# A change to a kernel

A Trainium2 kernel in raw Bass. Each change is traced through the code before it is run; then its result is given, and at the end why.

## The inputs

From the reference program:

~~~python
kernel_name = 'mk_vit_tower_d2_tok_img4096_r4_d197e6'
~~~

The reference program's inputs, by name, type and shape:

~~~text
x: float32 [32, 64, 64, 2]
L0_tok_A_abslog: float32 [64, 64]
L0_tok_A_phase: float32 [64, 64]
L0_attn_Wq: float32 [1024, 1024]
L0_attn_Wk: float32 [1024, 1024]
L0_attn_Wv: float32 [1024, 1024]
L0_attn_Wo: float32 [1024, 1024]
L0_ffn_w_idx: int32 [1024, 1024]
L0_ffn_absmax: float32 [16384]
L0_ffn_bias: float32 [1024]
L1_attn_W_in: float32 [4096, 1024]
L1_attn_conv_w: float32 [2048, 4]
L1_attn_conv_b: float32 [2048]
L1_attn_Wx: float32 [96, 2048]
L1_attn_dt_ln_w: float32 [64]
L1_attn_b_ln_w: float32 [16]
L1_attn_c_ln_w: float32 [16]
L1_attn_Wdt: float32 [2048, 64]
L1_attn_dt_bias: float32 [2048]
L1_attn_A: float32 [2048, 16]
L1_attn_D_param: float32 [2048]
L1_attn_W_out: float32 [1024, 2048]
L1_ffn_W_base: float32 [1024, 1024]
L1_ffn_b_base: float32 [1024]
L1_ffn_W_router: float32 [8, 1024]
L1_ffn_A: float32 [8, 16, 1024]
L1_ffn_B: float32 [8, 1024, 16]
~~~

## The kernel

This version passes the check below. Parts that the changes do not touch are left out, as marked.

~~~python
from contextlib import ExitStack
import numpy as np
import concourse.bass as bass
from concourse import mybir
F32 = mybir.dt.float32
F32R = mybir.dt.float32r
BF16 = mybir.dt.bfloat16
I32 = mybir.dt.int32
ALU = mybir.AluOpType
ACT = mybir.ActivationFunctionType
AXX = mybir.AxisListType.X
P = 128
NSEQ, S, E = 32, 64, 1024
NMODE = 64
KC = E // P
NB = 8
NBLK = NSEQ // NB
T = NB * S
DI = 2048
DC = DI // P
NST, RDT, TAPS = 16, 64, 4
PRM = RDT + 2 * NST
# ... lines 23 to 29 left out
QKV0, WO0, FFN0, WIN0, GATE0, WOUT0, LA0, LB0, BASE0, NSTRIP = 0, 24, 32, 40, 56, 72, 88, 89, 90, 98
RAW = 2
SPL = 4
AHEAD = 3
# ... lines 34 to 120 left out
class Own:
    def __init__(self, eng, sem, start=0):
        self.eng, self.sem, self.start, self.n = eng, sem, start, 0
    def link(self, ins):
        self.n += 1
        ins.then_inc(self.sem, 1)
        self.eng.wait_ge(self.sem, self.start + self.n)
def tower(nc, ins, out, nblk=NBLK, stop=9):
    with ExitStack() as ctx:
        def sem(name):
            return ctx.enter_context(nc.semaphore(name))
        def sb(name, shape, dt=F32, c=ctx):
            return c.enter_context(nc.sbuf_tensor("sb_" + name, shape, dt))
# ... lines 134 to 141 left out
        bias = sb("bias", [P, KC, 2])
        lnw = sb("lnw", [P, 1])
        def C(name, a=0, n=None):
            c0, w = CCOL[name]
            return cst[:, c0 + a:c0 + (w if n is None else a + n)]
        with ExitStack() as c:
# ... lines 148 to 162 left out
            with ExitStack() as c2:
                etab = sb("etab", [P, S, 32], F32, c2)
                etabs = sb("etabs", [P, S, 12], F32, c2)
                wrk = sb("wrk", [P, 2, S, 32], F32, c2)
                xin = sb("xin", [P, 2, S, NSEQ], F32, c2)
            with ExitStack() as c2:
                low = sb("low", [P, 2, FG, 4, 32], F32, c2)
                low_im = sb("low_im", [P, FG, 4, 32], F32, c2)
                high_ = sb("high", [P, 2, 2, FG, NBLK, KC, NB], F32, c2)
        xs = sb("xs", [P, T])
        hs = xs
        with ExitStack() as c:
            cb_lo = sb("cb_lo", [P, 2, NB, 4, S], F32, c)
        h = sb("h", [P, KC, T])
        raw = sb("raw", [P, RAW, KC, P])
        wh = sb("wh", [P, SPL, KC, P], F32R)
        wl = sb("wl", [P, SPL, KC, P], F32R)
        u = sb("u", [P, DC, T])
        with ExitStack() as c:
            ah = sb("ah", [P, KC, T], F32R, c)
            al = sb("al", [P, KC, T], F32R, c)
            xc = sb("xc", [P, KC, T], F32, c)
            xh = sb("xh", [P, KC, T], F32R, c)
            xl = sb("xl", [P, KC, T], F32R, c)
            rstd = sb("rstd", [P, T], F32, c)
            rcos = sb("rcos", [P, NB, S], F32, c)
            rsin = sb("rsin", [P, NB, S], F32, c)
            with ExitStack() as c2:
                qc = sb("qc", [P, T], F32, c2)
                qs = sb("qs", [P, T], F32, c2)
                kc = sb("kc", [P, T], F32, c2)
                ks = sb("ks", [P, T], F32, c2)
                vf = sb("vf", [P, T], F32, c2)
                vT = sb("vT", [P, T], F32, c2)
                sm = sb("sm", [P, NB, S], F32, c2)
                pT = sb("pT", [P, T], F32, c2)
# ... lines 199 to 208 stand in the diff
            wT = sb("wT", [P, T], F32, c)
# ... lines 210 to 215 stand in the diff
            xsh = sb("xsh", [P, T], F32R, c)
            xsl = sb("xsl", [P, T], F32R, c)
            pick = sb("pick", [P, NST, P], F32R, c)
        with ExitStack() as c:
            cb_hi = sb("cb_hi", [P, 2, NB, 4, S], F32, c)
            dgB = sb("dgB", [P, XT, NQ, 2, 4, 32], F32, c)
            wst = sb("wst", [P, RING, NB, 4, S], F32, c)
            twin = sb("twin", [P, 2, T], F32, c)
            gin = sb("gin", [P, 2, T], F32, c)
            dA = sb("dA", [P, RING, NB, 4, S], F32, c)
# ... lines 226 to 231 left out
        with ExitStack() as c:
# ... lines 233 to 235 left out
        psg = ctx.enter_context(nc.psum_tensor("psg", [P, 4, 512], F32))
        psx = ctx.enter_context(nc.psum_tensor("psx", [P, 4, 512], F32))
# ... lines 238 to 246 left out
        s_h0 = sem("s_h0")
# ... lines 248 to 253 left out
        s_diag, s_keep = sem("s_diag"), sem("s_keep")
        s_dqa = [sem(f"s_dqa{n}") for n in range(2)]
        s_raw = [sem(f"s_raw{n}") for n in range(RAW)]
        s_wh, s_wl, s_strip = sem("s_wh"), sem("s_wl"), sem("s_strip")
# ... lines 258 to 260 left out
        s_mean, s_xc, s_sq, s_squ = sem("s_mean"), sem("s_xc"), sem("s_sq"), sem("s_squ")
# ... lines 262 to 272 left out
        s_prm, s_prms, s_prmA, s_xs = sem("s_prm"), sem("s_prms"), sem("s_prmA"), sem("s_xs")
# ... lines 274 to 280 left out
        s_own = {n: sem(f"s_own_{n}") for n in ("norm", "soft", "conv", "scale", "prm", "sp", "y", "route")}
# ... lines 282 to 287 left out
        s_rout, s_w16, s_wTm, s_wT, s_hw, s_hwh, s_hwl = (sem(n) for n in (
# ... lines 289 to 293 left out
        CR_STRIP, CR_WL, CR_UPD, CR_CONV, CR_U, CR_GT = 1, 2, 4, 4, 2, 4
# ... lines 295 to 303 left out
        def slot(b, i):
            return (b * NSTRIP + i) % SPL
# ... lines 306 to 320 left out
        def _(sp):
# ... lines 322 to 333 left out
            for dst, src in ((wxT[:, :, :], ins["wx"]),
                             (a_sb[:, :], ins["a"]), (wr[:, :, :], ins["wr"]), (conv[:, :, :], ins["conv"]),
                             (bias[:, :, :], ins["bias"]), (lnw[0:PRM, :], ins["lnw"])):
# ... lines 337 to 349 left out
            def strips(b, i0, n4, src, s0):
                with loop(sp, n4) as jj:
                    for q in range(4):
                        i = i0 + q
                        sp.wait_ge(s_wl, b * NSTRIP + jj * 4 + (i - RAW) + 1 + CR_WL)
                        sp.dma_start(raw[:, i % RAW, :, :].rearrange("p k c -> p (k c)"), src[jj * 4 + (s0 + q)]
                                     ).then_inc(s_raw[i % RAW], 16)
            def first_strips(b, i0=0, i1=4):
                for i in range(i0, i1):
                    sp.wait_ge(s_wl, b * NSTRIP + i - RAW + 1 + CR_WL)
                    sp.dma_start(raw[:, i % RAW, :, :].rearrange("p k c -> p (k c)"), ins["w"][i]
                                 ).then_inc(s_raw[i % RAW], 16)
            for b in range(nblk):
                if stop >= 2:
                    if b == 0:
# ... lines 365 to 373 stand in the diff
                    strips(b, FFN0, 2, w_ffn, 0)
                if stop >= 4:
                    strips(b, WIN0, 4, ins["w"], WIN0 - KC)
                    sp.wait_ge(s_upd, b * UPDS + 16 + CR_UPD)
# ... lines 378 to 382 left out
                    for i in range(WOUT0, WOUT0 + 4):
                        sp.wait_ge(s_wl, b * NSTRIP + i - RAW + 1 + CR_WL)
# ... lines 385 to 396 left out
                            sp.wait_ge(s_dm, b * DC + m + 1 + CR_DM)
                            sp.dma_start(wdt[:, q, :], ins["wdt"][m + 2]).then_inc(s_wdt[q], 16)
                    sp.wait_ge(s_p, b * DC * G + DC * G)
                    settle(sp)
# ... lines 401 to 406 stand in the diff
                    for i in range(LA0, NSTRIP):
                        sp.wait_ge(s_wl, b * NSTRIP + i - RAW + 1 + CR_WL)
                        sp.dma_start(raw[:, i % RAW, :, :].rearrange("p k c -> p (k c)"), ins["w"][i - KC]
                                     ).then_inc(s_raw[i % RAW], 16)
                if b + 1 < nblk:
                    first_strips(b + 1)
# ... lines 413 to 420 left out
        def _(pool):
            pool.sem_inc(s_out, 16)
            def split(b, i0, jj=0):
                i = b * NSTRIP + jj * 4 + i0
                pool.wait_ge(s_wh, i + 1)
                pool.tensor_tensor(rest(b, i0), raw[:, i0 % RAW, :, :],
                                   high(b, i0).bitcast(F32), ALU.subtract).then_inc(s_wl, 1)
            def splits(b, i0, i1):
                for i in range(i0, i1):
                    split(b, i)
            def split_loop(b, i0, n4):
                with loop(pool, n4) as jj:
                    for q in range(4):
                        split(b, i0 + q, jj)
            pool.sem_inc(s_wl, CR_WL)
# ... lines 436 to 461 left out
        def _(act):
            A = act.activation
            act.sem_inc(s_strip, CR_STRIP)
# ... lines 465 to 474 left out
            def masks(i):
# ... lines 476 to 481 left out
                for j in range(BY_ACT[i]):
# ... lines 483 to 485 left out
                    A(away[:, at % 2, :, :], dqf[:, q, :, :], ACT.Abs, bias=C("minus", BY_DVE[i] + j, 1)).then_inc(s_away, 1)
# ... lines 487 to 489 left out
                    A(mka[:, at % RING_ACT, :, :], away[:, at % 2, :, :], ACT.Relu, bias=C("one"), scale=-1.0).then_inc(s_mka, 1)
            def copies(g):
                for n in range(4 * g, 4 * g + 4):
                    act.wait_ge(s_filt, n + 1)
                    A(hT[:, :, :, :, 2 * n:2 * n + 2].rearrange("p b k c e -> p (b k c) e"),
                      psg[:, n % 4, :].rearrange("p (e x) -> p x e", e=2), ACT.Copy).then_inc(s_hT, 1)
# ... lines 496 to 498 left out
            A(tab[:, 0, :, :], tab[:, 0, :, :], ACT.Sin, bias=0.0).then_inc(s_tabA, 1)
            masks(2)
            act.wait_ge(s_tab, TAB_SIN[1])
            A(tab[:, 1, :, :], tab[:, 1, :, :], ACT.Sin, bias=0.0).then_inc(s_tabA, 1)
            masks(3)
            act.wait_ge(s_tab, TAB_SIN[2])
            A(tabs[:, :, :, :], tabs[:, :, :, :], ACT.Sin, bias=0.0).then_inc(s_tabA, 1)
# ... lines 506 to 509 left out
            A(etab[:, :, :], etab[:, :, :], ACT.Exp).then_inc(s_tabA, 1)
            A(etabs[:, :, :], etabs[:, :, :], ACT.Exp).then_inc(s_tabA, 1)
            A(gco[:, 2, :], mode[:, 0, :], ACT.Exp).then_inc(s_tabA, 1)
# ... lines 513 to 518 left out
            def split(b, i0, jj=0):
                act.wait_ge(s_raw[i0 % RAW], 16 * (b * (NSTRIP // RAW) + strip_use(i0, jj, RAW) + 1))
                if b or i0 >= SPL:
                    act.wait_ge(s_strip, strip_done(b, jj * 4 + (i0 - SPL)))
                A(high(b, i0), raw[:, i0 % RAW, :, :], ACT.Copy).then_inc(s_wh, 1)
            def norm(b, L):
                for k in range(KC):
                    act.wait_ge(s_xc, b * LNU + L * KC + k + 1)
# ... lines 527 to 535 stand in the diff
                own = Own(act, s_act, b * U_ACT + min(L, 3) + L // 3)
                own.link(A(tA[:, :], psx[:, 1, :], ACT.Ln, bias=C("eps_ln")))
                A(tB[:, :], tA[:, :], ACT.Exp, scale=-0.5).then_inc(s_r0, 1)
            def mean_copy(b):
                act.wait_ge(s_fm, b + 1)
                A(tA[:, :], psx[:, 0, :], ACT.Copy).then_inc(s_fmc, 1)
            U_ACT = 4 + 1
            act.wait_ge(s_cst, 16 * 6)
            for b in range(nblk):
                act.preload_act_table_set(LN_EXP)
# ... lines 546 to 554 stand in the diff
                            A(sm[:, :, :], sm[:, :, :], ACT.Exp, scale=0.125).then_inc(s_exp, 1)
                        if j < KC:
                            split(b, 3 * j + 3)
                        if j >= 1:
# ... lines 559 to 561 left out
                            A(pT[:, :], psg[:, 3, :], ACT.Copy).then_inc(s_ptc, 1)
                        if j < KC:
                            split(b, 3 * j + 4)
                        if j >= 1:
                            act.wait_ge(s_ao, b * KC + j)
                            if b == 0 and j == 1:
                                act.wait_ge(s_keep, 32)
                            A(ah[:, j - 1, :], ao[:, :, :].rearrange("p b s -> p (b s)"), ACT.Copy).then_inc(s_ah, 1)
                        if j < KC:
                            split(b, 3 * j + 5)
# ... lines 572 to 574 left out
                            A(vf[:, :], psg[:, 2, :], ACT.Copy).then_inc(s_v, 1)
                    with loop(act, 2) as jj:
                        for q in range(4):
                            if stop >= 3:
                                split(b, WO0 + AHEAD + q, jj)
                            elif q < 1:
                                pass
                    if stop == 2:
                        for i in range(WO0 + AHEAD, FFN0):
                            split(b, i)
                if stop >= 3:
                    norm(b, 1)
                    if stop >= 4:
                        with loop(act, 2) as jj:
                            for q in range(4):
                                split(b, FFN0 + AHEAD + q, jj)
                    else:
                        for i in range(FFN0 + AHEAD, WIN0):
# ... lines 593 to 598 stand in the diff
                            split(b, WIN0 + AHEAD + q, jj)
                            act.wait_ge(s_conv, b * DC + m + 1 + CR_CONV)
                            A(u[:, bass.ds(m, 1), :].rearrange("p o t -> p (o t)"),
                              cv[:, q % 2, :, :].rearrange("p b s -> p (b s)"), ACT.Silu,
                              bias=conv[:, bass.ds(m, 1), TAPS:TAPS + 1].rearrange("p o t -> p (o t)")).then_inc(s_u, 1)
                    def soft(m):
                        x = psg[:, 2, :]
# ... lines 606 to 609 left out
                        A(spt[:, 0, :], x, ACT.Abs, bias=dt_bias).then_inc(s_sp, 1)
                        A(dlt[:, m % 2, :], x, ACT.Relu, bias=dt_bias).then_inc(s_sp, 1)
                        act.wait_ge(s_sp, at + 2)
                        A(x, spt[:, 0, :], ACT.Exp, scale=-1.0).then_inc(s_sp, 1)
                        act.wait_ge(s_sp, at + 3)
                        A(spt[:, 1, :], x, ACT.Identity, bias=C("one")).then_inc(s_sp1, 1)
                        act.wait_ge(s_sp1, b * DC + m + 1)
                        A(spt[:, 0, :], spt[:, 1, :], ACT.Ln).then_inc(s_sp2, 1)
                    def settled(m):
                        act.wait_ge(s_dlt, b * DC + m + 1 + CR_DLT)
                        A(dlt[:, m % 2, :], psg[:, 2, :], ACT.Copy).then_inc(s_dlc, 1)
                    def transposed(m):
# ... lines 622 to 624 left out
                        A(duT[:, m % 2, :], psg[:, 3, :], ACT.Copy).then_inc(s_duT, 1)
                    def diagonal(m):
                        act.wait_ge(s_y, b * DC + m - 1 + CR_Y)
                        A(dgD[:, m % 2, :], C("ident"), ACT.Copy, scale=conv[:, m, TAPS + 2:TAPS + 3]).then_inc(s_dgD, 1)
                    def parts(m):
# ... lines 630 to 632 left out
                        for r in range(2):
                            ins_ = A(twin[:, r, :], psg[:, r, :], ACT.Copy)
                        ins_.then_inc(s_part, 1)
                    def decay(m, k):
# ... lines 637 to 639 left out
                        for n in range(4):
                            ins_ = A(dA[:, (m * NQ + k) % RING, :, n, 1:S], dlt[:, m % 2, :].rearrange("p (b s) -> p b s", b=NB)[:, :, 1:S],
                                     ACT.Exp, scale=a_sb[:, m * NST + 4 * k + n:m * NST + 4 * k + n + 1])
                        ins_.then_inc(s_dA, 1)
                    def prm_square():
                        act.wait_ge(s_prm, 2 * b + 1)
                        A(sq[0:PRM, 0, :], psx[0:PRM, 0, :], ACT.Square).then_inc(s_prms, 1)
# ... lines 647 to 654 stand in the diff
                    def spread_even(k):
                        act.wait_ge(s_hst, 16 * b + 16)
                        for n in (4 * k, 4 * k + 2):
                            act.wait_ge(s_bcm, b * NST + n + 1)
                            A((cb_lo, cb_hi)[n // 8][:, n // 4 % 2, :, n % 4, :],
                              psx[:, n % 4, :].rearrange("p (b s) -> p b s", b=NB), ACT.Copy).then_inc(s_bc[0], 1)
                    for m in range(DC):
                        split(b, GATE0 + AHEAD + m)
                        act.wait_ge(s_gr, b * DC + m + 1)
                        act.wait_ge(s_gst[m % 2], b * 16 * (DC // 2) + m // 2 * 16 + 16)
                        A(gt[:, m % 2, :], psg[:, m % 2, :], ACT.Silu).then_inc(s_gt, 1)
# ... lines 666 to 668 left out
                        if m == 0:
                            A(pick[0:PRM, :, :], C("ident", RDT + NST, NST)[0:PRM, :].unsqueeze(2).to_broadcast([PRM, NST, P]),
# ... lines 671 to 703 left out
                            transposed(m + 1)
                            decay(m + 1, 1)
                            diagonal(m + 1)
                    parts(DC - 1)
# ... lines 708 to 728 stand in the diff
            mm = pe.matmul
            pe.wait_ge(s_mode, 80)
            pe.wait_ge(s_diag, 16)
            def dequant(i):
# ... lines 733 to 735 left out
                def codes(n, mask, first, last):
                    for part in range(PART0[n], PART0[n + 1]):
                        for r in range(2):
                            ins_ = mm(psx[64 * r:64 * r + 64, q, :], dg[:, part, :].bitcast(BF16), mask[:, r, :],
# ... lines 740 to 749 left out
            def filters(g):
                pe.wait_ge(s_px, g + 1)
                for n in range(FG // 2):
# ... lines 753 to 755 left out
                    for e in range(2):
                        for part in range(2):
                            ins_ = mm(psg[:, at % 4, 256 * e:256 * e + 256], low[:, g % 2, 2 * n + e, :, :].rearrange("p a b -> p (a b)"),
# ... lines 759 to 762 left out
                dequant(i)
            for g in range(S // FG):
                filters(g)
                for i in LATE[g]:
# ... lines 767 to 773 stand in the diff
                for w_, x_ in ((wh, X), (wl, X), (wh, Xl)):
                    for k in range(KC):
# ... lines 776 to 781 stand in the diff
            def normed(b, L):
                return (lambda k: pe.wait_ge(s_xh, b * LNU + L * KC + k + 1),
                        lambda k: pe.wait_ge(s_xl, b * LNU + L * KC + k + 1))
            def over_tiles(bank, weights, x, k):
                for c in range(4):
                    ins_ = mm(psx[32 * c:32 * c + 32, bank, :], weights(k + c), x(k + c), start=(k == 0), stop=(k == 4))
                return ins_
# ... lines 789 to 795 stand in the diff
            def pair_of(b, i0, banks, X, Xl, ready):
                def highs(k):
                    ready[0](k)
                    for s in range(2):
                        for n, w_ in enumerate((wh, wl)):
                            mm(psg[:, banks[s], :], w_[:, slot(b, i0 + s), k, :], X[:, k, :], start=(k == 0 and n == 0), stop=False)
                def lows(s, ks):
                    for k in ks:
                        ready[1](k)
                        ins_ = mm(psg[:, banks[s], :], wh[:, slot(b, i0 + s), k, :], Xl[:, k, :], start=False, stop=(k == KC - 1))
                        if k == KC - 1:
                            ins_.then_inc(s_strip, 1)
                for s in range(2):
                    pe.wait_ge(s_wl, b * NSTRIP + i0 + s + 1 + CR_WL)
                return highs, lows
            def strip_pair(b, i0, banks, X, Xl, ready, L):
                highs, lows = pair_of(b, i0, banks, X, Xl, ready)
# ... lines 813 to 819 left out
            def strip_over_two(b, i0, jj, bank, X, Xl, ready):
                for s in range(2):
                    pe.wait_ge(s_wl, b * NSTRIP + jj * 4 + i0 + s + 1 + CR_WL)
                    for k in range(KC):
                        ready[0](k + KC * s)
                        for n, w_ in enumerate((wh, wl)):
                            mm(psg[:, bank, :], w_[:, slot(b, i0 + s), k, :], X[:, k + KC * s, :],
                               start=(k == 0 and n == 0 and s == 0), stop=False)
                for s in range(2):
# ... lines 829 to 832 left out
                    ins_.then_inc(s_strip, 1)
# ... lines 834 to 839 left out
                    ins_ = over_tiles(0, lambda n: C("over32"), lambda n: block_in(b, n), k)
                ins_.then_inc(s_fm, 1)
            def mean_fold(b):
                pe.wait_ge(s_fmc, b + 1)
                mm(psx[:, 0, :], C("mean"), tA[:, :], start=True, stop=True).then_inc(s_mean, 1)
            def norm(b, L):
                pe.wait_ge(s_hs, (3 * b + L) * (KC + 1))
                mm(psx[:, 0, :], C("mean"), hs[:, :], start=True, stop=True).then_inc(s_mean, 1)
            def upd(b, n):
                pe.wait_ge(s_upd, b * UPDS + n + CR_UPD)
# ... lines 850 to 857 left out
            for b in range(nblk):
                if stop >= 2:
# ... lines 860 to 862 left out
                    def turned(j):
                        pe.wait_ge(s_prob, b * KC + j)
                        for t in range(4):
                            ins_ = pe.transpose(psg[:, 3, t * P:(t + 1) * P],
                                                sm[:, 2 * t:2 * t + 2, :].rearrange("p b s -> p (b s)"), C("ident"))
                        ins_.then_inc(s_ptm, 1)
                    def weighted(j):
                        pe.wait_ge(s_ptc, b * KC + j)
                        settle(pe)
                        for par in range(2):
                            for bb in range(par, NB, 2):
                                for e in range(2):
                                    r0 = 64 * par
                                    ins_ = mm(psx[64 * e:64 * e + 64, 2 + par, bb * S:(bb + 1) * S],
                                              vf[r0:r0 + 64, (bb // 2) * P + 64 * e:(bb // 2) * P + 64 * e + 64],
                                              pT[r0:r0 + 64, (bb // 2) * P + 64 * e:(bb // 2) * P + 64 * e + 64],
                                              start=True, stop=True)
                        ins_.then_inc(s_pv, 1)
                    def logits(j):
# ... lines 882 to 885 left out
                        for e in range(2):
                            for bb in range(NB):
                                r0 = 64 * e
                                ins_ = mm(psx[r0:r0 + 64, 2 + e, bb * S:(bb + 1) * S],
                                          qc[r0:r0 + 64, bb * S:(bb + 1) * S], kc[r0:r0 + 64, bb * S:(bb + 1) * S],
                                          start=True, stop=True)
                        ins_.then_inc(s_logit, 1)
                    def values(j):
                        pe.wait_ge(s_vT, b * KC + j + 1)
                        for t in range(T // P):
                            ins_ = pe.transpose(psg[:, 2, t * P:(t + 1) * P], vT[:, t * P:(t + 1) * P], C("ident"))
                        ins_.then_inc(s_vtm, 1)
                    if b >= 1:
                        upd(b - 1, 24 + 7)
                    strip_pair(b, 0, (0, 1), xh, xl, normed(b, 0), 0)
                    strip(b, 2, 0, 2, xh, xl)
                    pe.wait_ge(s_qk, b * 16 + 1)
                    strip(b, 3, 0, 0, xh, xl)
                    logits(0)
                    values(0)
                    for j in range(1, KC):
# ... lines 907 to 918 stand in the diff
                                                                   lambda k: pe.wait_ge(s_al, b * KC + k + 1)))
                    for k in range(KC - 1):
                        highs(k)
                    turned(KC)
                    for s in range(2):
                        lows(s, range(3))
                    weighted(KC)
# ... lines 926 to 931 left out
                if stop >= 3:
                    norm(b, 1)
                    out_loop(b, FFN0, 1, xh, xl, normed(b, 1), 1)
                if stop >= 4:
                    norm(b, 2)
                    for m in range(DC):
                        if m == 0:
                            pe.wait_ge(s_conv, b * DC + 1 - 3 + CR_CONV)
                            strip_pair(b, WIN0, (0, 1), xh, xl, normed(b, 2), 2)
                        if m >= 2:
                            pe.wait_ge(s_conv, b * DC + m - 3 + CR_CONV)
                            strip(b, WIN0 + m, 0, m % 4, xh, xl)
                    def tokens(a, i):
                        return a.rearrange("p (j t e) -> p j t e", j=2, e=2)[:, i // 2, :, i % 2]
                    def delta(m):
# ... lines 947 to 951 left out
                        mm(psg[:, 2, :], wdt[:, m % 2, :], xs[0:RDT, :], start=True, stop=True).then_inc(s_dm, 1)
# ... lines 953 to 961 left out
                    def drives(m, g):
# ... lines 963 to 966 left out
                        for e in range(2):
                            i = 2 * j + e
                            for r in range(2):
                                r0 = 64 * r
# ... lines 971 to 974 left out
                    def sums(m, k, half):
# ... lines 976 to 980 left out
                        for c in range(2):
                            for r in range(2):
                                r0 = 64 * r
# ... lines 984 to 1006 left out
                    def prm_means():
                        pe.wait_ge(s_prms, b + 1)
                        mm(psx[0:PRM, 1, :], C("rms", 0, PRM)[0:PRM, :], sq[0:PRM, 0, :], start=True, stop=True).then_inc(s_prm, 1)
# ... lines 1010 to 1015 left out
                    def c_rows(k):
                        if k == 0:
                            pe.wait_ge(s_pick, b + 1)
                        for n in range(4 * k, 4 * k + 4):
# ... lines 1020 to 1022 left out
                            mm(psx[:, n % 4, :], pick[0:PRM, n, :], xsl[0:PRM, :], start=False, stop=True).then_inc(s_bcm, 1)
# ... lines 1024 to 1061 left out
                    with loop(pe, 4) as jj:
                        for q in range(2):
                            upd(b, 16 + jj * 2 + q - 1)
                            if q == 0:
                                strip_over_two(b, WOUT0, jj, 0, yh, yl,
                                           (lambda k: pe.wait_ge(s_yh, b * DC + k + 1),
                                            lambda k: pe.wait_ge(s_yl, b * DC + k + 1)))
                            else:
                                strip(b, WOUT0 + 2, jj, q, yh, yl, True, False)
# ... lines 1071 to 1081 stand in the diff
                        ins_ = over_tiles(2, lambda n: wr[:, n, :], lambda n: xc[:, n, :], k)
                    ins_.then_inc(s_rout, 1)
                    for k in range(KC):
                        pe.wait_ge(s_xl, b * LNU + 3 * KC + k + 1)
                        if k == 4:
                            variance(b, 3)
                        ins_ = mm(psg[:, 3, :], wh[:, slot(b, LA0), k, :], xl[:, k, :], start=False, stop=(k == KC - 1))
                    ins_.then_inc(s_strip, 1)
                    def base(m):
                        upd(b, 24 + max(m - 3, 0))
                        strip(b, BASE0 + m, 0, m % 4, xh, xl, True, False)
                    def lora(m):
# ... lines 1094 to 1121 stand in the diff
        def _(v):
            tt, ts, stt = v.tensor_tensor, v.tensor_scalar, v.scalar_tensor_tensor
            v.sem_inc(s_dm, CR_DM)
            v.sem_inc(s_u, CR_U)
# ... lines 1126 to 1134 left out
            own = Own(v, s_tab)
            reg, reg2 = wrk[:, 0, :, :], wrk[:, 1, :, :]
            ph = mode[:, 1, :]
            def masks(i):
# ... lines 1139 to 1142 left out
                for j in range(BY_DVE[i]):
# ... lines 1144 to 1146 left out
                    ts(mkd[:, at % RING_DVE, :, :], dqf[:, q, :, :], C("code", j, 1), None, ALU.is_equal).then_inc(s_mkd, 1)
            def weights(i):
# ... lines 1149 to 1153 left out
                tt(dqw[:, q, :], psx[:, q, :], dqa[:, q, :], ALU.mult).then_inc(s_dq, 1)
            def reduce_turns(dst, ang, tmp, cols):
# ... lines 1156 to 1222 left out
            for e in range(2):
# ... lines 1224 to 1227 left out
                own.link(stt(g2, gim, C("gmix", 4 * e + 3, 1), g2, ALU.mult, ALU.add))
# ... lines 1229 to 1232 left out
            for e in range(2):
# ... lines 1234 to 1236 left out
                own.link(tt(coef[:, e, :, :], coef[:, e, :, :], x, ALU.add))
            masks(7)
            def powers(g):
# ... lines 1240 to 1245 left out
                for e in range(2):
                    for blk in range(NBLK):
                        tt(high_[:, g % 2, e, :, blk, :, :],
                           coef[:, e, a:z, blk * NB:(blk + 1) * NB].unsqueeze(2).to_broadcast([P, FG, KC, NB]),
                           tabs[:, e, a:z, 4:12].unsqueeze(3).to_broadcast([P, FG, KC, NB]), ALU.mult)
# ... lines 1251 to 1254 left out
                tt(low[:, g % 2, :, :, :], low[:, g % 2, :, :, :], low_im[:, :, :, :], ALU.add).then_inc(s_px, 1)
            powers(0)
            masks(8)
            for g in range(S // FG):
                if g + 1 < S // FG:
                    powers(g + 1)
                for i in LATE[g]:
# ... lines 1262 to 1272 stand in the diff
            def norm(b, L):
                def low(k):
                    v.wait_ge(s_xh, b * LNU + L * KC + k + 1)
                    tt(xl[:, k, :], xc[:, k, :], xh[:, k, :].bitcast(F32), ALU.subtract).then_inc(s_xl, 1)
# ... lines 1277 to 1279 left out
                else:
# ... lines 1281 to 1283 left out
                    for k in range(KC):
                        centre(b, L, k)
                        if k >= 2:
                            low(k - 2)
# ... lines 1288 to 1294 stand in the diff
                    own.link(tt(rcos[:, :, :], over_b("cos"), r, ALU.mult))
                    own.link(tt(rsin[:, :, :], over_b("sin"), r, ALU.mult))
            def scaled(b, at, x):
                Own(v, s_own["scale"], b * SCALES + at).link(tt(x, x, rstd[:, :], ALU.mult))
# ... lines 1299 to 1303 left out
            def add_to_sum(b, L, m):
                v.wait_ge(s_upd, b * UPDS + (L - 1) * 8 + m + 1 + CR_UPD)
                v.wait_ge(s_hs, (3 * b + L - 1) * (KC + 1) + m + 1)
                tt(hs[:, :], hs[:, :], hk(m), ALU.add).then_inc(s_hs, 1)
            def add_loop(b, i0, which, L=None):
                if L is not None:
                    start_sum(b, L)
                for m in range(KC):
                    if True:
# ... lines 1313 to 1315 left out
                        else:
                            v.wait_ge(s_strip, strip_done(b, m + i0))
                        if which is None:
                            if m == 0 and b >= 1:
                                v.wait_ge(s_out, 16 * b + 16)
                            tt(h[:, m, :], block_in(b, m), psg[:, q, :], ALU.add).then_inc(s_upd, 1)
                        else:
                            scaled(b, m + 2 + which * KC, psg[:, q, :])
                            stt(hk(m), psg[:, q, :], bias[:, m, which:which + 1],
                                hk(m), ALU.add, ALU.add).then_inc(s_upd, 1)
# ... lines 1326 to 1333 left out
            for b in range(nblk):
                if stop >= 2:
                    norm(b, 0)
                    for j in range(KC + 1):
# ... lines 1338 to 1355 left out
                        if j < KC:
                            for t, (xcos, xsin) in enumerate(((qc, qs), (kc, ks))):
                                v.wait_ge(s_strip, strip_done(b, 3 * j + t))
# ... lines 1359 to 1364 left out
                            for t, xsin in enumerate((qs, ks)):
# ... lines 1366 to 1368 left out
                                v.stream_shuffle(psx[:, t, :], xsin[:, :], [n ^ 1 for n in range(32)]).then_inc(s_perm, 1)
# ... lines 1370 to 1377 left out
                        if j < KC:
                            for t, xcos in enumerate((qc, kc)):
                                v.wait_ge(s_qk, b * 16 + 2 * j + 1 + t)
                                v.wait_ge(s_perm, b * 16 + 2 * j + 1 + t)
                                tt(xcos[:, :], xcos[:, :], psx[:, t, :], ALU.add).then_inc(s_rot, 1)
                        if j >= 1:
                            v.wait_ge(s_ah, b * KC + j)
                            v.wait_ge(s_ao, b * KC + j)
                            if b == 0 and j == 1:
                                v.wait_ge(s_keep, 32)
                            tt(al[:, j - 1, :], ao[:, :, :].rearrange("p b s -> p (b s)"), ah[:, j - 1, :].bitcast(F32),
                               ALU.subtract).then_inc(s_al, 1)
                        if j < KC:
                            v.wait_ge(s_strip, strip_done(b, 3 * j + 2))
                            if j >= 1:
                                v.wait_ge(s_vtm, b * KC + j)
                            tt(vT[:, :], psg[:, 2, :], rstd[:, :], ALU.mult).then_inc(s_vT, 1)
# ... lines 1395 to 1399 left out
                if stop >= 4:
                    v.wait_ge(s_upd, b * UPDS + 16 + CR_UPD)
                    norm(b, 2)
                    with loop(v, DC // 4) as jj:
                        for q in range(4):
# ... lines 1405 to 1410 left out
                            v.wait_ge(s_strip, strip_done(b, m + WIN0))
# ... lines 1412 to 1414 left out
                            for d in (1, 2, 3):
                                ins_ = stt(y[:, :, d:S], x[:, :, 0:S - d], tap(3 - d), y[:, :, d:S], ALU.mult, ALU.add)
# ... lines 1417 to 1419 left out
                    def soft_sum(m):
                        x = psg[:, 2, :]
                        own = Own(v, s_own["sp"], b * 3 * DC + m * 3)
                        v.wait_ge(s_sp1, b * DC + m + 1)
                        own.link(stt(x, spt[:, 1, :], 1.0, x, ALU.subtract, ALU.subtract))
                        own.link(tt(x, dlt[:, m % 2, :], x, ALU.subtract))
                    def drive_sum(m):
                        x = psg[:, 2, :]
                        own = Own(v, s_own["sp"], b * 3 * DC + m * 3 + 2)
# ... lines 1429 to 1431 left out
                        own.link(tt(x, spt[:, 0, :], x, ALU.add))
                        tt(du[:, :], x, u[:, m, :], ALU.mult).then_inc(s_dlt, 1)
                    def gated(m):
                        v.wait_ge(s_fin, b * DC + m + 1)
                        v.wait_ge(s_gin[m % 2], 16 * (b * (DC // 2) + m // 2 + 1))
                        tt(u[:, m, :], psg[:, 2, :], gin[:, m % 2, :], ALU.mult).then_inc(s_y, 1)
                    def scan(m, g):
# ... lines 1439 to 1445 left out
                        v.tensor_tensor_scan(wst[:, x, 4 * j:4 * j + 4, :, :].rearrange("p b n s -> p (b n s)"),
                                             dA[:, x, 4 * j:4 * j + 4, :, :].rearrange("p b n s -> p (b n s)"),
                                             psx[:, 2 * j:2 * j + 2, :].rearrange("p a t -> p (a t)"), 0.0,
                                             ALU.mult, ALU.add).then_inc(s_scan, 1)
# ... lines 1450 to 1456 stand in the diff
                        tt(xsl[0:PRM, :], xs[0:PRM, :], xsh[0:PRM, :].bitcast(F32), ALU.subtract).then_inc(s_xsl, 1)
                    def diagonals():
                        v.wait_ge(s_bt, b + 1)
                        for i in range(XT):
                            for e in range(2):
                                ins_ = tt(dgB[:, i, :, e, :, :],
                                          psg[:, 3, i * PRM + RDT:i * PRM + RDT + NST].rearrange("p (k n) -> p k n", n=4)
                                          .unsqueeze(3).to_broadcast([P, NQ, 4, 32]),
                                          C("token", 32 * e, 32).unsqueeze(1).unsqueeze(1).to_broadcast([P, NQ, 4, 32]), ALU.mult)
                        ins_.then_inc(s_dgB, 1)
                    def spread_odd(k):
                        v.wait_ge(s_hst, 16 * b + 16)
                        for n in (4 * k + 1, 4 * k + 3):
                            v.wait_ge(s_bcm, b * NST + n + 1)
                            v.tensor_copy((cb_lo, cb_hi)[n // 8][:, n // 4 % 2, :, n % 4, :],
                                          psx[:, n % 4, :].rearrange("p (b s) -> p b s", b=NB)).then_inc(s_bc[1], 1)
                    for m in range(DC):
                        v.wait_ge(s_strip, strip_done(b, m + GATE0))
                        tt(psg[:, m % 2, :], psg[:, m % 2, :], rstd[:, :], ALU.mult).then_inc(s_gr, 1)
# ... lines 1476 to 1501 left out
                    with loop(v, 4) as jj:
                        for q in range(2):
                            m = jj * 2 + q
                            v.wait_ge(s_strip, strip_done(b, m * 2 + 1 + WOUT0))
                            tt(hk(m), hk(m), psg[:, q, :], ALU.add).then_inc(s_upd, 1)
                            add_to_sum(b, 3, m)
                if stop >= 5:
# ... lines 1509 to 1519 left out
                    tt(tB[:, :], psx[:, 2, :], rstd[:, :], ALU.mult).then_inc(s_lg, 1)
# ... lines 1521 to 1543 left out
                    v.wait_ge(s_strip, strip_done(b, LA0))
                    tt(wT[:, :], wT[:, :], psg[:, 3, :], ALU.mult).then_inc(s_hw, 1)
                    v.wait_ge(s_hw, b + 1)
# ... lines 1547 to 1595 left out
~~~

## The check

Each version is built for the chip and then run in the instruction-level simulator with its race detector on. The run must end, and the outputs must be finite and agree with the reference within bounds. A version can fail by a data race, a semaphore race, a deadlock, NaN or inf, wrong values, a read of memory that it has not written, or a refusal by the build. The simulator fills memory that was never written with NaN and refuses most reads of bytes that still belong to an earlier tile. The race detector takes semaphore waits and drains, with what follows from them, as order. Queue order serves between TensorE's matmuls and transposes, except in the row-tile case below; on another engine it does not order a compute instruction's write after an earlier compute instruction's read, whatever the distance. It also counts as data races, when nothing orders them, two engines on one PSUM bank and 32-partition quadrant, reads included; two matmuls from different row tiles of one tiling mode into one bank and quadrant; and two Pool instructions in which different Q7 cores both read or both write the same 16 partitions, the cores being counted from each operand's start partition. A wait on an engine's compute instruction covers its earlier compute instructions. Most reads of SBUF or PSUM bytes last written under another tensor's name are refused, padding included.

## Change 1, to the kernel above

~~~diff
--- before.py
+++ after.py
@@ -199,10 +199,8 @@
                 ao = sb("ao", [P, NB, S], F32, c2)
                 smx = sb("smx", [P, 2, NB], F32, c2)
             with ExitStack() as c2:
-                sq = sb("sq", [P, 4, T], F32, c2)
+                sq = sb("sq", [P, KC, T], F32, c2)
                 tA = sb("tA", [P, T], F32, c2)
-                tB = sb("tB", [P, T], F32, c2)
-                cv = sb("cv", [P, 2, NB, S], F32, c2)
                 rt = sb("rt", [P, 8, 32], F32, c2)
         with ExitStack() as c:
             lb = [sb(f"lb{n}", [P, KC, P], F32R, c) for n in range(2)]
@@ -210,6 +208,10 @@
             w16 = sb("w16", [P, T // P, P], F32, c)
             hwh = sb("hwh", [P, T], F32R, c)
             hwl = sb("hwl", [P, T], F32R, c)
+        with ExitStack() as c:
+            sb("over_x_and_w", [P, 3 * KC + 4, T], F32, c)
+            tB = sb("tB", [P, T], F32, c)
+            cv = sb("cv", [P, 2, NB, S], F32, c)
         with ExitStack() as c:
             sb("over_a", [P, 2 * KC, T], F32, c)
             gt = sb("gt", [P, 2, T], F32, c)
@@ -365,9 +367,8 @@
                         first_strips(0, 0, 2)
                         for n in (2, 3, 1):
                             sp.dma_start(h0[n], hT[:, n, :, :, :].rearrange("p k b s -> p k (b s)")).then_inc(s_keep if n > 1 else s_h0, 16)
-                        first_strips(0, 2, 4)
-                        sp.wait_ge(s_h0, 16)
-                        sp.wait_ge(s_keep, 32)
+                            if n > 1:
+                                first_strips(0, n, n + 1)
                     strips(b, QKV0 + 4, 5, ins["w"], 4)
                     strips(b, WO0, 2, ins["w"], WO0)
                 if stop >= 3:
@@ -401,6 +402,9 @@
                     sp.dma_start(h[:, :, :], h0[b]).then_inc(s_hld, 16)
                     strips(b, WOUT0 + 4, 3, ins["w"], WOUT0 + 4 - KC)
                     if b + 1 < nblk:
+                        if b == 0:
+                            sp.wait_ge(s_h0, 16)
+                            sp.wait_ge(s_keep, 32)
                         sp.wait_ge(s_yl, (b + 1) * DC)
                         sp.dma_start(u[:, 0:KC, :], h0[b + 1]).then_inc(s_h, 16)
                 if stop >= 5:
@@ -527,9 +531,7 @@
                     if L == 0 and b >= 1:
                         act.wait_ge(s_xfree, b)
                     A(xh[:, k, :], xc[:, k, :], ACT.Copy).then_inc(s_xh, 1)
-                    if k == 4:
-                        act.wait_ge(s_squ, 8 * b + 2 * L + 1)
-                    A(sq[:, k % 4, :], xc[:, k, :], ACT.Square).then_inc(s_sq, 1)
+                    A(sq[:, k, :], xc[:, k, :], ACT.Square).then_inc(s_sq, 1)
                 act.wait_ge(s_squ, 8 * b + 2 * L + 2)
                 A(tA[:, :], psx[:, 1, :], ACT.Copy).then_inc(s_sqc, 1)
                 act.wait_ge(s_var, 4 * b + L + 1)
@@ -546,9 +548,11 @@
                 if stop >= 2:
                     if b == 0:
                         mean_copy(0)
-                    for i in range(AHEAD):
+                    for i in range(AHEAD if b else 2):
                         split(b, i)
                     norm(b, 0)
+                    if b == 0:
+                        split(b, 2)
                     for j in range(KC + 1):
                         if j >= 1:
                             act.wait_ge(s_ein, b * KC + j)
@@ -593,6 +597,8 @@
                             split(b, i)
                 if stop >= 4:
                     norm(b, 2)
+                    if b == 0:
+                        act.wait_ge(s_h0, 16)
                     with loop(act, DC // 4) as jj:
                         for q in range(4):
                             m = jj * 4 + q
@@ -647,8 +653,8 @@
                     def prm_root():
                         act.wait_ge(s_prm, 2 * b + 2)
                         own = Own(act, s_act, b * U_ACT + 3)
-                        own.link(A(tA[0:PRM, :], psx[0:PRM, 1, :], ACT.Ln, bias=C("eps_rms")[0:PRM, :]))
-                        A(tB[0:PRM, :], tA[0:PRM, :], ACT.Exp, scale=-0.5).then_inc(s_prmA, 1)
+                        own.link(A(tB[0:PRM, :], psx[0:PRM, 1, :], ACT.Ln, bias=C("eps_rms")[0:PRM, :]))
+                        A(tB[0:PRM, :], tB[0:PRM, :], ACT.Exp, scale=-0.5).then_inc(s_prmA, 1)
                     def prm_high():
                         act.wait_ge(s_xs, b + 1)
                         A(xsh[0:PRM, :], xs[0:PRM, :], ACT.Copy).then_inc(s_xsh, 1)
@@ -708,21 +714,22 @@
                     act.wait_ge(s_y, (b + 1) * DC + CR_Y)
                     for m in range(DC):
                         A(yh[:, m, :], u[:, m, :], ACT.Copy).then_inc(s_yh, 1)
-                    for i in range(WOUT0 + AHEAD, BASE0 + 1 if stop >= 5 else LA0):
+                    for i in range(WOUT0 + AHEAD, BASE0 + 2 if stop >= 5 else LA0):
                         split(b, i)
                 if stop >= 5:
                     norm(b, 3)
-                    split(b, BASE0 + 1)
                     split(b, BASE0 + 2)
+                    split(b, BASE0 + 3)
                     act.wait_ge(s_rex, 2 * b + 1)
                     A(rt[:, 5, 0:4], rt[:, 5, 0:4], ACT.Exp).then_inc(s_rex, 1)
+                    split(b, BASE0 + 4)
                     act.wait_ge(s_wTm, b + 1)
                     A(wT[:, :], psx[:, 1, :], ACT.Copy).then_inc(s_wT, 1)
                     act.wait_ge(s_hw, b + 1)
                     A(hwh[:, :], wT[:, :], ACT.Copy).then_inc(s_hwh, 1)
                     if b + 1 < nblk:
                         mean_copy(b + 1)
-                    for i in range(BASE0 + 3, NSTRIP):
+                    for i in range(BASE0 + 5, NSTRIP):
                         split(b, i)
         @block.tensor
         def _(pe):
@@ -767,7 +774,7 @@
                     dequant(i)
             pe.wait_ge(s_cst, 16 * 6)
             pe.wait_ge(s_dq, HALVES)
-            def strip(b, i0, jj, bank, X, Xl, start=True, stop_=True, k0=0):
+            def strip(b, i0, jj, bank, X, Xl, start=True, stop_=True, k0=0, between=None):
                 pe.wait_ge(s_wl, b * NSTRIP + jj * 4 + i0 + 1 + CR_WL)
                 s_ = slot(b, i0)
                 n = 0
@@ -776,6 +783,8 @@
                         ins_ = mm(psg[:, bank, :], w_[:, s_, k, :], x_[:, k0 + k, :],
                                   start=start and n == 0, stop=stop_ and n == 3 * KC - 1)
                         n += 1
+                        if n == KC + 4 and between:
+                            between()
                         if n == 2 * KC and isinstance(jj, int) and i0 + 4 * jj == NSTRIP - 1:
                             ins_.then_inc(s_xfree, 1)
                 return ins_.then_inc(s_strip, 1)
@@ -789,7 +798,7 @@
             def stat(b, L, k):
                 if k % 4 == 3:
                     pe.wait_ge(s_sq, b * LNU + L * KC + k + 1)
-                    over_tiles(1, lambda n: C("over32"), lambda n: sq[:, n % 4, :], k - 3).then_inc(s_squ, 1)
+                    over_tiles(1, lambda n: C("over32"), lambda n: sq[:, n, :], k - 3).then_inc(s_squ, 1)
             def variance(b, L):
                 pe.wait_ge(s_sqc, 4 * b + L + 1)
                 mm(psx[:, 1, :], C("mean"), tA[:, :], start=True, stop=True).then_inc(s_var, 1)
@@ -907,12 +916,16 @@
                         if j >= 2:
                             pe.wait_ge(s_qk, b * 16 + 2 * j - 1)
                             strip(b, 3 * j, 0, 0, xh, xl)
-                        turned(j)
+                        if j >= 2:
+                            turned(j)
                         pe.wait_ge(s_qk, b * 16 + 2 * j)
                         strip(b, 3 * j + 1, 0, 1, xh, xl)
-                        weighted(j)
+                        if j >= 2:
+                            weighted(j)
+                        else:
+                            turned(j)
                         pe.wait_ge(s_v, b * KC + j)
-                        strip(b, 3 * j + 2, 0, 2, xh, xl)
+                        strip(b, 3 * j + 2, 0, 2, xh, xl, between=None if j >= 2 else lambda: weighted(1))
                         logits(j)
                         values(j)
                     highs, lows = pair_of(b, WO0, (0, 1), ah, al, (lambda k: pe.wait_ge(s_ah, b * KC + k + 1),
@@ -1071,11 +1084,14 @@
                                 strip(b, WOUT0 + 3, jj, q, yh, yl, False, True, KC)
                 if stop >= 5:
                     norm(b, 3)
-                    pe.wait_ge(s_wl, b * NSTRIP + LA0 + 1 + CR_WL)
+                    upd(b, 24)
+                    for i in (LA0, BASE0):
+                        pe.wait_ge(s_wl, b * NSTRIP + i + 1 + CR_WL)
                     for k in range(KC):
                         pe.wait_ge(s_xh, b * LNU + 3 * KC + k + 1)
-                        for n, w_ in enumerate((wh, wl)):
-                            mm(psg[:, 3, :], w_[:, slot(b, LA0), k, :], xh[:, k, :], start=(k == 0 and n == 0), stop=False)
+                        for i, q in ((LA0, 3), (BASE0, 0)):
+                            for n, w_ in enumerate((wh, wl)):
+                                mm(psg[:, q, :], w_[:, slot(b, i), k, :], xh[:, k, :], start=(k == 0 and n == 0), stop=False)
                         stat(b, 3, k)
                     settle(pe)
                     for k in (0, 4):
@@ -1094,28 +1110,32 @@
                         for n, (w_, x_) in enumerate(((high, hwh), (rest, hwh), (high, hwl))):
                             ins_ = mm(psg[:, m % 4, :], w_(b, LB0)[:, m, :], x_[:, :], start=False, stop=(n == 2))
                         ins_.then_inc(s_base, 1)
-                    base(0)
+                    for k in range(KC):
+                        ins_ = mm(psg[:, 0, :], wh[:, slot(b, BASE0), k, :], xl[:, k, :], start=False, stop=False)
+                    ins_.then_inc(s_strip, 1)
+                    base(1)
                     pe.wait_ge(s_lg, b + 1)
                     for t in range(T // P):
                         ins_ = mm(psx[:, 3, t * NEXP:(t + 1) * NEXP], tB[:, t * P:(t + 1) * P], C("pick8"), start=True, stop=True)
                         if t == 0:
                             ins_.then_inc(s_strip, 1)
                     ins_.then_inc(s_rT, 1)
-                    base(1)
+                    base(2)
                     pe.wait_ge(s_w16, b + 1)
                     for t in range(T // P):
                         ins_ = pe.transpose(psx[:, 1, t * P:(t + 1) * P], w16[:, t, :], C("ident"))
                     ins_.then_inc(s_wTm, 1)
                     if b + 1 < nblk:
                         first_mean(b + 1)
-                    base(2)
+                    pe.wait_ge(s_hw, b + 1)
+                    base(3)
                     pe.wait_ge(s_hwl, b + 1)
                     pe.wait_ge(s_wl, b * NSTRIP + LB0 + 1 + CR_WL)
-                    for m in range(3):
+                    for m in range(4):
                         lora(m)
                     if b + 1 < nblk:
                         mean_fold(b + 1)
-                    for m in range(3, KC):
+                    for m in range(4, KC):
                         base(m)
                         lora(m)
         @block.vector
@@ -1262,11 +1282,11 @@
                     masks(i)
             for i in range(HALVES - 2, HALVES):
                 weights(i)
-            def newton(own, var, eps, r0, tmp, r):
-                own.link(stt(tmp, var, eps, r0, ALU.add, ALU.mult))
-                own.link(tt(tmp, tmp, r0, ALU.mult))
-                own.link(ts(tmp, tmp, -0.5, 1.5, ALU.mult, ALU.add))
-                own.link(tt(r, r0, tmp, ALU.mult))
+            def newton(own, var, eps, r0, r):
+                own.link(stt(var, var, eps, r0, ALU.add, ALU.mult))
+                own.link(tt(var, var, r0, ALU.mult))
+                own.link(ts(var, var, -0.5, 1.5, ALU.mult, ALU.add))
+                own.link(tt(r, var, r0, ALU.mult))
             def centre(b, L, k):
                 x = h[:, k, :] if L else block_in(b, k)
                 tt(xc[:, k, :], x, psx[:, 0, :], ALU.subtract).then_inc(s_xc, 1)
@@ -1288,7 +1308,7 @@
                     low(KC - 2)
                     low(KC - 1)
                 v.wait_ge(s_r0, 4 * b + L + 1)
-                newton(Own(v, s_own["norm"], b * 16 + L * 4), psx[:, 1, :], C("eps_ln"), tB[:, :], tA[:, :], rstd[:, :])
+                newton(Own(v, s_own["norm"], b * 16 + L * 4), psx[:, 1, :], C("eps_ln"), tB[:, :], rstd[:, :])
                 if L == 0:
                     r = rstd[:, :].rearrange("p (b s) -> p b s", b=NB)
                     own = Own(v, s_own["scale"], b * SCALES)
@@ -1450,7 +1470,7 @@
                     def prm_norm():
                         v.wait_ge(s_prmA, b + 1)
                         own = Own(v, s_own["prm"], b * 4)
-                        newton(own, psx[0:PRM, 1, :], C("eps_rms")[0:PRM, :], tB[0:PRM, :], tA[0:PRM, :], tB[0:PRM, :])
+                        newton(own, psx[0:PRM, 1, :], C("eps_rms")[0:PRM, :], tB[0:PRM, :], tB[0:PRM, :])
                         stt(xs[0:PRM, :], psx[0:PRM, 0, :], lnw[0:PRM, :], tB[0:PRM, :], ALU.mult, ALU.mult).then_inc(s_xs, 1)
                     def prm_low():
                         v.wait_ge(s_xsh, b + 1)
~~~

### Trace

1. The hunks in order.
 - Allocation: `sq` grows from 4 to KC=8 T-tiles. `tB` and `cv` leave the second `c2`, and a new stack places them behind `over_x_and_w` of 3*KC+4 T-tiles.
 - sp: the first strips are interleaved with the h0 stores, and the `s_h0`/`s_keep` waits move to before the `h0[b+1]` load.
 - act `norm`: the `s_squ` wait at k==4 goes and `sq[:, k, :]` is used.
 - act start: block 0 splits two strips, then norm, then strip 2. A `s_h0` wait is added after `norm(b, 2)`.
 - `prm_root`: works in `tB` instead of `tA`.
 - act tail: the splits of BASE0+1..+4 come earlier.
 - pe `strip`: a `between` hook. `stat` reads `sq[:, n]`.
 - pe attention: `turned(1)`/`weighted(1)` move later.
 - - pe tail: BASE0, in bank 0, is fused with LA0, in bank 3, and `lora` covers 4 first.
 - vector `newton`: in place in PSUM, without `tmp`.

2. Space. One T-tile is 512*4 = 2 KiB. The second `c2` was 4+1+1+2 tiles plus `rt` 1 KiB, 17 KiB. It is now 16+2+1 = 19 KiB. The first `c2` holds eight tiles, `ao` and `smx` (64 B), about 18.1 KiB. The peak grows by under 1 KiB. `cst` is left out, so no total can be formed.

3. Where do `tB` and `cv` land? After `u`, each `with ExitStack() as c:` begins at one base, since the earlier one has released its tensors. `cb_lo` before `h` shows the same overlay. In the first stack, counted in T-tiles, `ah` is 0-7, `al` 8-15, `xc` 16-23, `xh` 24-31, `xl` 32-39, `rstd` 40, `rcos` 41, `rsin` 42, and `c2` runs from 43.

4. A test of that reading on the neighbours. `over_a` is 2*KC = 16 tiles, which covers `ah` and `al`. `gt` takes 16-17, `xsh` 18, `xsl` 19 and `pick` (16*128*4 = 8 KiB) 20-23, so these four fill exactly `xc`. `lb` (4 tiles), `wT`, `w16`, `hwh` and `hwl` fill exactly 0-7, `ah`. The base is confirmed twice.

5. `over_x_and_w` is 3*8+4 = 28 tiles. So `tB` is tile 28 and `cv` is tiles 29-30. In `xh` (24-31) these are `xh[:, 4, :]`, `xh[:, 5, :]` and `xh[:, 6, :]`. Before the change they were tiles 48 to 50, clear of every x tensor.

6. Is `xh` dead when `tB` is written? In act `norm(b, L)`, `A(xh[:, k, :], xc[:, k, :], ACT.Copy)` fills k=0..7. Then, after `s_var`, `A(tB[:, :], tA[:, :], ACT.Exp, scale=-0.5)` writes tile 28. At b=0, L=0 this comes after `xh[:, 4]` is made.

7. Who reads `xh[:, 4]` afterwards? PE runs `strip_pair(b, 0, (0, 1), xh, xl, ...)`, then `strip(b, 2, 0, 2, xh, xl)`, whose loop reads `x_[:, k0 + k, :]` with x_ = xh for k=0..7. Nothing rewrites `xh` between: the next writer is `norm(b, 1)`. Strips 3 to 23 read it too.

8. Is strip 2 ordered after the `tB` write? At b=0 the new code has `split(b, 2)` after `norm(b, 0)` on act. PE's strip 2 waits `s_wl` for index 2. Pool raises that after `pool.wait_ge(s_wh, i + 1)`, and act raises `s_wh` after the Exp on its queue. A wait on an engine's compute instruction covers its earlier compute instructions, so the Exp stands before strip 2. At k=4 strip 2 then reads bytes last written under the name `tB`, which the simulator refuses. Even without the name check, the product would use rsqrt values in place of x.

9. Could the overlap be a race first? The Exp follows `s_var`, raised by PE's `variance`. For the pair, the place of that call is in left-out lines (813 to 819). In the printed norm 3 it comes at k==4 after the `s_xl` wait for k=4, hence after Vector's `low(4)` has read `xh[:, 4]` and after all the highs. If the pair has the same form, the earlier reads are ordered and only the later refusal remains. If not, a race on these bytes is conceivable. The refusal stands either way.

10. `cv` repeats the fault. In the WIN loop the convolution results lie in `cv` (tiles 29-30) while PE reads `xh[:, 5]` and `xh[:, 6]` for WIN0+m. `prm_root` also writes `tB` during the gate phase, when gate strips still need `xh`. These come later.

11. `sq` with 8 slots: does dropping `s_squ` at k==4 lose a guard? k=4..7 now write slots that PE's first group does not read. The previous norm ended on `s_squ` at 8*b+2*L+2, which covers both groups. This closes.

12. `newton` in place: `stt(var, var, eps, r0, ...)` has one tensor from PSUM and `tB` in SBUF, so it respects the Trainium skill's limit of one PSUM tensor input per VectorE instruction. `own.link` waits between the four instructions. The last computes r0*var, as before.

13. `prm_root` in place on `tB`: the `Ln` is linked before the `Exp` by `own.link`, an ordered exact overlap on ScalarE.

14. sp waits: `first_strips(0, 2, 3)` waits `s_wl` >= 0-2+3 = 1 above CR_WL, which needs the split of strip 0. Act makes strips 0 and 1 before norm, so no cycle appears. The load from `h0[b + 1]` still follows `s_h0` and `s_keep`.

15. PE attention: `turned(1)` follows strip 4, and `weighted(1)` runs at n == 12 inside strip 5, whose bank is psg 2, while `weighted` writes psx 2 and 3. The open group in psg 2 is not touched. `settle(pe)` is left out.

16. Tail: `upd(b, 24)` frees bank 0 before the fused LA0/BASE0 highs in banks 3 and 0, so their groups do not share a bank. `s_strip` rises for LA0, BASE0, BASE0+1, then rT. Act's split of BASE0+4 reuses BASE0's slot, and `base(1)` needs only the split of BASE0+1, made before norm. No cycle is seen, though `strip_done` is left out.

17. Weighing: the placement in steps 5 to 8 is certain on every schedule and is met in the first block's third strip. The expected failure is a refused read of `xh[:, 4, :]` whose bytes hold `tB`. A race report on the same bytes is the next likeliest. The rest of the change appears to close.

Verdict before the run: it reads memory that it has not written, or goes out of bounds (chance of passing: 12 in 100).

### Result

The version read memory that it had not written, or went out of bounds.

~~~text
RuntimeError: Attempt to read data for sbuf tensor sb_xh (id: 45) accessed memory that's potentially conflicting with
  - sb_tB (line 133, 
~~~

## Trying a fix

Step 8 names this fault: `sb_xh` (id 45) is read where `sb_tB` was written; line 133 is the helper `sb`. Step 10 adds `cv`. With `5 * KC + 8` tiles ahead, `tB` and `cv` regain tiles 48 to 50, over `sq` slots 5 to 7.

~~~diff
--- before.py
+++ after.py
@@ -210,5 +210,5 @@
             hwl = sb("hwl", [P, T], F32R, c)
         with ExitStack() as c:
-            sb("over_x_and_w", [P, 3 * KC + 4, T], F32, c)
+            sb("over_x_and_w", [P, 5 * KC + 8, T], F32, c)
             tB = sb("tB", [P, T], F32, c)
             cv = sb("cv", [P, 2, NB, S], F32, c)
~~~

`tB` and `cv` end at tile 51, where `tA` begins, so the peak stays. In `norm`, `tB` is written after the `s_squ` wait, when `sq` is dead; the next norm's squares wait for `s_xc`, raised after `newton`. `cv` lives only between norms 2 and 3. The risk is a left-out use, or a second fault in the attention or tail reorder that the refusal in block 0 hid; neither shows in the printed lines. Chance of passing: 80 in 100.

The patched version passed the check.

The pass confirms that `tB` and `cv` may share slots 5 to 7 of `sq`; it was not run on a chip. The patch cures the fault, adds no wait and keeps the rest of the change. `newton` is not the last reader of `tB`: the `pick8` matmuls read it after norm 3. The pass covers that order, but tests no reordering hunk alone.

## Why change 1 failed

The rule comes from the check: most reads of bytes last written under another tensor's name are refused. In the kernel before the change `tB` and `cv` stood behind `rsin`, clear of `xh`, and that placement alone kept the QKV strips' input whole.

A chip would be harmed (not run): by the code, the matmuls would take rsqrt values for a chunk of the centred input that `xh` holds.

The trace in hindsight. The forecast before the first run was right. Steps 5 to 8 decided it and hold. The overlay base in steps 3 and 4 was inferred from sizes, and the message's pair of tensors agrees with it. Step 9 leaned on the left-out place of `variance` in the pair; the result reports the read, not a race, but does not name the instruction. The `cv` overlap of step 10 is real by the same arithmetic, though no run met it alone, and the patched version lacks it. Step 16 left `strip_done` unseen; the patched version's pass supports that order in the simulator.

To carry over. When a buffer moves into an overlay sized by a filler tensor, add up the tiles from the shared base, name the tensor that the new offset hits, and list that tensor's remaining reads after the buffer's first write.
